# Softmax layers: row sums moved from TensorE matmuls to accumulating ScalarE exponentials, with the score buffers, semaphores and PSUM reuse reworked around them

A Trainium2 kernel in raw Bass, reviewed for correctness before it was run.

## The reference

~~~python
import numpy as np
import jax
import jax.numpy as jnp
def _softmax(x, axis=-1):
    return jax.nn.softmax(x, axis=axis)
def _gelu(x):
    return jax.nn.gelu(x, approximate=True)
def _silu(x):
    return jax.nn.silu(x)
def _sigmoid(x):
    return jax.nn.sigmoid(x)
def _layernorm(x, axis=-1, eps=1e-05):
    m = jnp.mean(x, axis=axis, keepdims=True)
    v = jnp.var(x, axis=axis, keepdims=True)
    return (x - m) / jnp.sqrt(v + eps)
def _scatter_add(tgt, idx, src, axis=0):
    return tgt.at[idx].add(src)
def _segment_sum(src, seg, n):
    return jax.ops.segment_sum(src, seg, n)
kernel_name = 'mk_adj_resnorm_d2_adj_r2_a1091d'
def setup_inputs(seed: int=0):
    np.random.seed(seed)
    _w = jnp.asarray
    def _rec_inputs():
        import jax
        import jax.numpy as jnp
        _gk = jax.random.key(seed)
        x = -0.0004039 + 1 * jax.random.normal(jax.random.fold_in(_gk, 1), (128, 64, 384), jnp.float32)
        _w = (1.0 + jnp.arange(64, dtype=jnp.float32)) ** (-0.5)
        _w = _w / _w.mean()
        _pij = jnp.clip(0.0625 * _w[:, None] * _w[None, :], 0.0, 1.0)
        _a = jax.random.uniform(jax.random.fold_in(_gk, 2), (128, 64, 64)) < _pij
        _af = _a.astype(jnp.float32)
        adj = _af
        return (x, adj)
    x, adj = _rec_inputs()
    def _L0_gnn_setup():
        import jax, jax.numpy as jnp
        import numpy as np
        B, S, H, L = (32, 256, 384, 2)
        def _layer_norm(z, a, b, eps=0.001):
            mu = jnp.mean(z, axis=-1, keepdims=True)
            sigma = jnp.std(z, axis=-1, keepdims=True, ddof=1)
            return (z - mu) / (sigma + eps) * a + b
        key = jax.random.key(seed)
        ks = jax.random.split(key, 6)
        hidden_state = jax.random.normal(ks[0], (B, S, H), dtype=jnp.float32)
        adjacency_matrix = (jax.random.uniform(ks[1], (B, S, S)) < 0.2).astype(jnp.float32)
        W_left = 0.05 * jax.random.normal(ks[2], (L, H, H), dtype=jnp.float32)
        W_right = 0.05 * jax.random.normal(ks[3], (L, H, H), dtype=jnp.float32)
        W_lin = 0.05 * jax.random.normal(ks[4], (L, H, H), dtype=jnp.float32)
        b_lin = jnp.zeros((L, H), dtype=jnp.float32)
        ln_a = jnp.ones((L, H), dtype=jnp.float32)
        ln_b = jnp.zeros((L, H), dtype=jnp.float32)
        return {'hidden_state': hidden_state, 'adjacency_matrix': adjacency_matrix, 'W_left': W_left, 'W_right': W_right, 'W_lin': W_lin, 'b_lin': b_lin, 'ln_a': ln_a, 'ln_b': ln_b}
    _L0_gnn_all = _L0_gnn_setup()
    _L0_gnn_in = {k: v for k, v in _L0_gnn_all.items() if k in ('W_left', 'W_right', 'W_lin', 'b_lin', 'ln_a', 'ln_b')}
    del _L0_gnn_all
    def _L1_gnn_setup():
        import jax, jax.numpy as jnp
        import numpy as np
        LN_EPS = 1e-12
        def _digcn_forward(hidden_state, adjacency_matrix, Wl, bl, Ws, bs, Wr, br, ln_w, ln_b):
            B, S, D = hidden_state.shape
            temper = jnp.asarray(D, jnp.float32) ** 0.5
            i = jnp.arange(S)
            upper = (i[None, :] > i[:, None]).astype(hidden_state.dtype)
            lower = (i[None, :] < i[:, None]).astype(hidden_state.dtype)
            def layer(h, params):
                wl, b_l, ws, b_s, wr, b_r, g, beta = params
                u = jnp.einsum('bid,bjd->bij', h, h) / temper
                a = jax.nn.softmax(u, axis=-1)
                delta = a * adjacency_matrix
                attn = delta / (jnp.sum(delta, axis=-1, keepdims=True) + 1e-10)
                hl = h @ wl.T + b_l
                hs = h @ ws.T + b_s
                hr = h @ wr.T + b_r
                diag_a = jnp.diagonal(attn, axis1=1, axis2=2)
                ctx = jnp.einsum('bij,bjd->bid', attn * upper, hl) + diag_a[..., None] * hs + jnp.einsum('bij,bjd->bid', attn * lower, hr)
                mean = ctx.mean(-1, keepdims=True)
                var = ctx.var(-1, keepdims=True)
                o = (ctx - mean) / jnp.sqrt(var + LN_EPS) * g + beta
                return (jax.nn.relu(o), None)
            out, _ = jax.lax.scan(layer, hidden_state, (Wl, bl, Ws, bs, Wr, br, ln_w, ln_b))
            return out
        key = jax.random.key(seed)
        ks = jax.random.split(key, 6)
        B, S, D, L = (8, 512, 384, 2)
        scale = (1.0 / D) ** 0.5
        hidden_state = jax.random.normal(ks[0], (B, S, D), jnp.float32)
        adjacency_matrix = (jax.random.uniform(ks[1], (B, S, S)) < 0.05).astype(jnp.float32)
        Wl = jax.random.normal(ks[2], (L, D, D), jnp.float32) * scale
        Ws = jax.random.normal(ks[3], (L, D, D), jnp.float32) * scale
        Wr = jax.random.normal(ks[4], (L, D, D), jnp.float32) * scale
        bl = jnp.zeros((L, D), jnp.float32)
        bs = jnp.zeros((L, D), jnp.float32)
        br = jnp.zeros((L, D), jnp.float32)
        ln_w = jnp.ones((L, D), jnp.float32)
        ln_b = jnp.zeros((L, D), jnp.float32)
        return dict(hidden_state=hidden_state, adjacency_matrix=adjacency_matrix, Wl=Wl, bl=bl, Ws=Ws, bs=bs, Wr=Wr, br=br, ln_w=ln_w, ln_b=ln_b)
    _L1_gnn_all = _L1_gnn_setup()
    _L1_gnn_in = {k: v for k, v in _L1_gnn_all.items() if k in ('Wl', 'bl', 'Ws', 'bs', 'Wr', 'br', 'ln_w', 'ln_b')}
    del _L1_gnn_all
    return {'x': x, 'adj': adj, 'L0_gnn_W_left': _L0_gnn_in['W_left'], 'L0_gnn_W_right': _L0_gnn_in['W_right'], 'L0_gnn_W_lin': _L0_gnn_in['W_lin'], 'L0_gnn_b_lin': _L0_gnn_in['b_lin'], 'L0_gnn_ln_a': _L0_gnn_in['ln_a'], 'L0_gnn_ln_b': _L0_gnn_in['ln_b'], 'L1_gnn_Wl': _L1_gnn_in['Wl'], 'L1_gnn_bl': _L1_gnn_in['bl'], 'L1_gnn_Ws': _L1_gnn_in['Ws'], 'L1_gnn_bs': _L1_gnn_in['bs'], 'L1_gnn_Wr': _L1_gnn_in['Wr'], 'L1_gnn_br': _L1_gnn_in['br'], 'L1_gnn_ln_w': _L1_gnn_in['ln_w'], 'L1_gnn_ln_b': _L1_gnn_in['ln_b']}
def reference(x, adj, L0_gnn_W_left, L0_gnn_W_right, L0_gnn_W_lin, L0_gnn_b_lin, L0_gnn_ln_a, L0_gnn_ln_b, L1_gnn_Wl, L1_gnn_bl, L1_gnn_Ws, L1_gnn_bs, L1_gnn_Wr, L1_gnn_br, L1_gnn_ln_w, L1_gnn_ln_b):
    import jax
    import jax.numpy as jnp
    def _L0_gnn_ref(hidden_state, adjacency_matrix, W_left, W_right, W_lin, b_lin, ln_a, ln_b):
        import jax, jax.numpy as jnp
        import numpy as np
        B, S, H, L = (32, 256, 384, 2)
        def _layer_norm(z, a, b, eps=0.001):
            mu = jnp.mean(z, axis=-1, keepdims=True)
            sigma = jnp.std(z, axis=-1, keepdims=True, ddof=1)
            return (z - mu) / (sigma + eps) * a + b
        temper = float(np.sqrt(H))
        adj = adjacency_matrix
        adj_tri = jnp.triu(adj, k=1)
        diag_mask = jnp.triu(adj, k=0) - adj_tri
        h = hidden_state
        for l in range(L):
            m_left = jnp.einsum('bsh,oh->bso', h, W_left[l])
            m_right = jnp.einsum('bsh,oh->bso', h, W_right[l])
            u_left = jnp.einsum('bih,bjh->bij', h, m_left) / temper
            u_right = jnp.einsum('bih,bjh->bij', h, m_right) / temper
            u = u_left * adj_tri + u_left * diag_mask + u_right * jnp.swapaxes(adj_tri, 1, 2)
            delta_exp_u = jnp.exp(u) * adj
            attention = delta_exp_u / (jnp.sum(delta_exp_u, axis=2, keepdims=True) + 1e-10)
            h_lin = jnp.einsum('bsh,oh->bso', h, W_lin[l]) + b_lin[l]
            ctx = jnp.matmul(attention, h_lin)
            h = jax.nn.relu(_layer_norm(ctx, ln_a[l], ln_b[l]))
        return h
    def _L1_gnn_ref(hidden_state, adjacency_matrix, Wl, bl, Ws, bs, Wr, br, ln_w, ln_b):
        import jax, jax.numpy as jnp
        import numpy as np
        LN_EPS = 1e-12
        def _digcn_forward(hidden_state, adjacency_matrix, Wl, bl, Ws, bs, Wr, br, ln_w, ln_b):
            B, S, D = hidden_state.shape
            temper = jnp.asarray(D, jnp.float32) ** 0.5
            i = jnp.arange(S)
            upper = (i[None, :] > i[:, None]).astype(hidden_state.dtype)
            lower = (i[None, :] < i[:, None]).astype(hidden_state.dtype)
            def layer(h, params):
                wl, b_l, ws, b_s, wr, b_r, g, beta = params
                u = jnp.einsum('bid,bjd->bij', h, h) / temper
                a = jax.nn.softmax(u, axis=-1)
                delta = a * adjacency_matrix
                attn = delta / (jnp.sum(delta, axis=-1, keepdims=True) + 1e-10)
                hl = h @ wl.T + b_l
                hs = h @ ws.T + b_s
                hr = h @ wr.T + b_r
                diag_a = jnp.diagonal(attn, axis1=1, axis2=2)
                ctx = jnp.einsum('bij,bjd->bid', attn * upper, hl) + diag_a[..., None] * hs + jnp.einsum('bij,bjd->bid', attn * lower, hr)
                mean = ctx.mean(-1, keepdims=True)
                var = ctx.var(-1, keepdims=True)
                o = (ctx - mean) / jnp.sqrt(var + LN_EPS) * g + beta
                return (jax.nn.relu(o), None)
            out, _ = jax.lax.scan(layer, hidden_state, (Wl, bl, Ws, bs, Wr, br, ln_w, ln_b))
            return out
        return _digcn_forward(hidden_state, adjacency_matrix, Wl, bl, Ws, bs, Wr, br, ln_w, ln_b)
    x = _layernorm(x + _L0_gnn_ref(x, adj, L0_gnn_W_left, L0_gnn_W_right, L0_gnn_W_lin, L0_gnn_b_lin, L0_gnn_ln_a, L0_gnn_ln_b), axis=-1)
    x = _layernorm(x + _L1_gnn_ref(x, adj, L1_gnn_Wl, L1_gnn_bl, L1_gnn_Ws, L1_gnn_bs, L1_gnn_Wr, L1_gnn_br, L1_gnn_ln_w, L1_gnn_ln_b), axis=-1)
    return x
_drawn_inputs = setup_inputs
def setup_inputs(seed=0):
    import zlib
    import numpy as np
    out = dict(_drawn_inputs(seed))
    spreads = {'L0_gnn_b_lin': (0.0, 0.1),
     'L0_gnn_ln_a': (1.0, 0.2),
     'L0_gnn_ln_b': (0.0, 0.1),
     'L1_gnn_bl': (0.0, 0.1),
     'L1_gnn_bs': (0.0, 0.1),
     'L1_gnn_br': (0.0, 0.1),
     'L1_gnn_ln_w': (1.0, 0.2),
     'L1_gnn_ln_b': (0.0, 0.1)}
    factors = {}
    for name, (base, spread) in spreads.items():
        noise = np.random.default_rng([zlib.crc32(name.encode()), seed]).standard_normal(out[name].shape)
        drawn = base * np.exp(spread * noise) if base else spread * noise
        out[name] = jnp.asarray(drawn.astype(out[name].dtype))
    for name, factor in factors.items():
        out[name] = (out[name] * factor).astype(out[name].dtype)
    return out
~~~

## The kernel before

This version passed the check below.

Parts that the change does not touch are left out, as marked.

~~~python
from contextlib import ExitStack
import numpy as np
import concourse.bass as bass
from concourse import mybir
ALU = mybir.AluOpType
ACT = mybir.ActivationFunctionType
AX = mybir.AxisListType
F32 = mybir.dt.float32
F32R = mybir.dt.float32r
BF16 = mybir.dt.bfloat16
P = 128
NT = 4
TOK = NT * P
STREAMS = 2
UNITS = 4
BIG = 1e30
C_EYE, C_LE, C_GT, C_LT, C_SEL, C_ROWS, C_COLS = 0, 128, 256, 384, 512, 1024, 1152
C_ALL = 1664
def constants_table():
    c = np.zeros((P, C_ALL), np.float32)
    j, i = np.arange(P)[:, None], np.arange(P)[None, :]
    c[:, C_EYE:C_EYE + P] = i == j
# ... lines 23 to 40 left out
class Shared:
    def __init__(self, nc, ctx, H, layers):
# ... lines 43 to 45 left out
        def sb(name, shape, dt=F32):
            return ctx.enter_context(nc.sbuf_tensor("b_" + name, shape, dt))
# ... lines 48 to 57 left out
        self.x_loaded = [ctx.enter_context(nc.semaphore(f"b_x_loaded{s}")) for s in range(STREAMS)]
        self.adj_loaded = [ctx.enter_context(nc.semaphore(f"b_adj_loaded{s}")) for s in range(STREAMS)]
def three_products(H_hi, H_lo, W_hi, W_lo):
    return ((H_hi, W_hi), (H_hi, W_lo), (H_lo, W_hi))
def gated_layers(nc, sh, x, adj, adj_t, w_left, w_right, w_lin_t, b_lin, ln_a, ln_b, table, x1,
                 next_w, next_b, next_ln_w, next_ln_b):
    H, KO, HC = sh.H, sh.KO, sh.HC
    const, w_hi, w_lo, x_in, a_tr = sh.const, sh.w_hi, sh.w_lo, sh.x_in, sh.a_tr
    LAYERS = w_left.shape[0]
    B = x.shape[0]
    PASSES = B * x.shape[1] // (TOK * STREAMS)
    SCALE = float(H) ** -0.5
    EPS = 1e-3
    QB, VB = 2 * KO, NT
    WN = QB + 2 * NT
    RING = 4
# ... lines 74 to 78 left out
    with ExitStack() as ctx:
        def sb(name, shape, dt=F32):
            return ctx.enter_context(nc.sbuf_tensor("g_" + name, shape, dt))
        def sem(name):
            return ctx.enter_context(nc.semaphore("g_" + name))
# ... lines 84 to 117 left out
        work = [ctx.enter_context(nc.psum_tensor(f"g_work{n}", [P, 512], F32)) for n in range(RING)]
        turn = [ctx.enter_context(nc.psum_tensor(f"g_turn{n}", [P, 512], F32)) for n in range(2)]
        score_ps = ctx.enter_context(nc.psum_tensor("g_score_ps", [P, NT, 2, P], F32))
# ... lines 121 to 440 left out
        def _(pool):
# ... lines 442 to 449 left out
            def keep_masks(i, s):
                pool.wait_ge(adj_loaded[s], 64 * (i + 1))
                tri = [const[:, c:c + P].unsqueeze(1).to_broadcast([P, NT, P]) for c in (C_LE, C_GT)]
                nc.gpsimd.tensor_tensor(keep_l[s][:], a_tr[s][:], tri[0], ALU.mult)
                nc.gpsimd.tensor_tensor(a_nat[s][:], a_nat[s][:], tri[1], ALU.mult).then_inc(keep_ready[s], 1)
            def value_lo(i, unit, t):
                pool.wait_ge(v_hi_ready, nth(i, unit, NT, t))
                nc.gpsimd.tensor_tensor(v_lo[:, t, 0:H], v_full[:, t, :], v_hi[:, t, 0:H].bitcast(F32),
                                        ALU.subtract).then_inc(v_lo_ready, 1)
                if t == 0:
                    nc.gpsimd.memset(v_hi[:, :, H:HC].bitcast(F32), 1.0)
                    nc.gpsimd.memset(v_lo[:, :, H:HC].bitcast(F32), 0.0).then_inc(ones_set, 1)
            def roots(i, unit):
                pool.wait_ge(var_ready, nth(i, unit, 1, 0))
                nc.gpsimd.tensor_tensor(sigma[:], var[:], powers[:, 0, :], ALU.pow).then_inc(sigma_ready, 1)
            def final_roots(i, s):
                pool.wait_ge(fvar_ready, i * STREAMS + s + 1)
                nc.gpsimd.tensor_tensor(frstd[s][:], fvar[:], powers[:, 1, :], ALU.pow).then_inc(frstd_ready, 1)
            def one_pass(i, last):
                for unit in range(UNITS):
# ... lines 470 to 485 left out
            for s in range(STREAMS):
                nc.gpsimd.memset(a_tr[s][:], 0.0).then_inc(cleared, 1)
                nc.gpsimd.memset(a_nat[s][:], 0.0).then_inc(cleared, 1)
            nc.gpsimd.memset(powers[:, 0, 0:2], 0.5).then_inc(stored[0], 16)
            nc.gpsimd.memset(powers[:, 0, 2:NT], 0.5).then_inc(stored[1], 16)
            nc.gpsimd.memset(powers[:, 1, :], -0.5).then_inc(powers_set, 1)
            pool.wait_ge(powers_set, 1)
            pool.wait_ge(const_in, 16)
# ... lines 494 to 503 left out
        def _(dve):
# ... lines 505 to 521 left out
            def mask_scores(i, unit):
# ... lines 523 to 526 left out
                nc.vector.tensor_tensor(score_l[:], score_ps[:, :, 0, :], keep_l[s][:], ALU.mult)
                nc.vector.tensor_tensor(score_r[:], score_ps[:, :, 1, :], a_nat[s][:], ALU.mult).then_inc(masked, 1)
                dve.wait_ge(masked, nth(i, unit, 1, 0))
                nc.vector.tensor_tensor(score_l[:], score_l[:], score_r[:], ALU.add).then_inc(score_ready, 1)
            def probabilities(i, unit):
                s = unit % STREAMS
                dve.wait_ge(exp_ready, nth(i, unit, 1, 0))
                nc.vector.tensor_tensor(prob[:], prob[:], a_tr[s][:], ALU.mult).then_inc(prob_ready, 1)
            def probabilities_lo(i, unit):
                dve.wait_ge(prob_hi_ready, nth(i, unit, 1, 0))
                nc.vector.tensor_tensor(prob_lo[:], prob[:], prob_hi[:].bitcast(F32), ALU.subtract)\
                    .then_inc(prob_lo_ready, 1)
            def biased_value(i, unit, t, uses=1):
# ... lines 540 to 542 left out
                nc.vector.tensor_tensor(v_full[:, t, :], work[use % RING][:, 0:H],
                                        bias[:, layer, :], ALU.add).then_inc(work_free, uses)
            def context_stats(i, unit, t):
                dve.wait_ge(ctx_ready, nth(i, unit, NT, t))
                nc.vector.bn_stats(stats[:, t, :], work[context_use(unit, t) % RING][:, 0:H])\
                    .then_inc(work_free, 1)
            def normalise(i, unit):
# ... lines 550 to 558 left out
                dve.wait_ge(sigma_ready, nth(i, unit, 1, 0))
                nc.vector.tensor_tensor(denom[:], denom[:], sigma[:], ALU.add).then_inc(denom_ready, 1)
                dve.wait_ge(denom_ready, nth(i, unit, 1, 0))
                nc.vector.reciprocal(rstd[:], denom[:]).then_inc(rstd_ready, 1)
# ... lines 563 to 566 left out
            def gain_and_shift(i, s, t):
                nc.vector.scalar_tensor_tensor(z[s][:, t, 0:H], z[s][:, t, 0:H], mv[:, t, 0:1], gain[:],
                                               ALU.subtract, ALU.mult).then_inc(gained, 1)
                dve.wait_ge(gained, i * (STREAMS * NT) + s * NT + t + 1)
                nc.vector.scalar_tensor_tensor(z[s][:, t, 0:H], z[s][:, t, 0:H], rstd[:, t:t + 1], shift[:],
                                               ALU.mult, ALU.add).then_inc(scaled, 1)
            def add_residual(i, s):
                dve.wait_ge(x_copied[s], 16 * (i + 1))
                for t in range(NT):
                    dve.wait_ge(scaled, i * (STREAMS * NT) + s * NT + t + 1)
                    nc.vector.scalar_tensor_tensor(z[s][:, t, 0:H], z[s][:, t, 0:H], 0.0, x_res[s][:, t, :],
                                                   ALU.max, ALU.add).then_inc(summed, 1)
            def final_stats(i, s, t):
                dve.wait_ge(summed, i * (STREAMS * NT) + s * NT + t + 1)
                nc.vector.bn_stats(fstats[:, t, :], z[s][:, t, 0:H]).then_inc(fstats_ready, 1)
            def final_var(i, s):
# ... lines 583 to 587 left out
                dve.wait_ge(fmean_ready, i * STREAMS + s + 1)
                nc.vector.tensor_tensor(fvar[:], fvar[:], fmv[:, :, 1], ALU.add).then_inc(fvar_ready, 1)
            def final_offset(i, s):
                dve.wait_ge(frstd_ready, i * STREAMS + s + 1)
                nc.vector.scalar_tensor_tensor(foffset[s][:], fmv[:, :, 0], -1.0, frstd[s][:], ALU.mult, ALU.mult)\
                    .then_inc(foffset_ready, 1)
            def final_normalise(i, s):
                dve.wait_ge(foffset_ready, i * STREAMS + s + 1)
                for t in range(NT // 2, NT):
                    nc.vector.tensor_scalar(z[s][:, t, 0:H], z[s][:, t, 0:H], frstd[s][:, t:t + 1], foffset[s][:, t:t + 1],
                                            ALU.mult, ALU.add).then_inc(last_ready, 1)
            def one_pass(i, last):
                for unit in range(UNITS):
# ... lines 601 to 659 left out
def softmax_layers(nc, sh, x1, adj_t, w_nbr_t, table, out):
    H, KO, HC = sh.H, sh.KO, sh.HC
# ... lines 662 to 664 left out
    LAYERS = w_nbr_t[0].shape[0]
    PASSES = x1.shape[0] // (TOK * STREAMS)
    SCALE = float(H) ** -0.5
    SIDES = 3
    VB = NT * SIDES
    WN = VB + NT
    RING = 4
    VF = 4
# ... lines 673 to 676 left out
    with ExitStack() as ctx:
        def sb(name, shape, dt=F32):
            return ctx.enter_context(nc.sbuf_tensor("s_" + name, shape, dt))
        def sem(name):
            return ctx.enter_context(nc.semaphore("s_" + name))
        rows_f = sb("rows_f", [NT, C_ALL - C_SEL])
        pick_row = sb("pick_row", [NT, NT, P], F32R)
        block_rows = sb("block_rows", [2, P], BF16)
        block_cols = sb("block_cols", [2, 4 * P], BF16)
        one = sb("one", [P, 1])
        power = sb("power", [P, NT])
        z = [sb(f"z{s}", [P, NT, H]) for s in range(STREAMS)]
        ht = [sb(f"ht{s}", [P, KO, 2, TOK], F32R) for s in range(STREAMS)]
        ht_hi = [h[:, :, 0, :] for h in ht]
        ht_lo = [h[:, :, 1, :] for h in ht]
        x_res = [sb(f"x_res{s}", [P, NT, H]) for s in range(STREAMS)]
        ht_full = sb("ht_full", [P, KO, TOK])
        v_hi = sb("v_hi", [P, NT, 2, HC], F32R)
        v_lo = sb("v_lo", [P, NT, 2, HC], F32R)
        v_full = sb("v_full", [P, VF, H])
        v_own = sb("v_own", [P, NT, H])
        row_max = sb("row_max", [P, NT])
        neg_max = sb("neg_max", [NT, P], F32R)
        score = sb("score", [P, NT, P])
        part = sb("part", [P, NT, P])
        expo = sb("expo", [P, NT, P])
        prob = [sb(f"prob{n}", [P, NT, P]) for n in range(2)]
        prob_hi = [sb(f"prob_hi{n}", [P, NT, P], F32R) for n in range(2)]
        prob_lo = [sb(f"prob_lo{n}", [P, NT, P], F32R) for n in range(2)]
        own = sb("own", [P, NT])
        stats = sb("stats", [P, NT, 6])
        mv = sb("mv", [P, NT, 2])
        total = sb("total", [P, NT])
        var = sb("var", [P, NT])
        rstd = sb("rstd", [P, NT])
        fmv = sb("fmv", [P, NT, 2])
        offset = sb("offset", [P, NT])
        foffset = [sb(f"foffset{s}", [P, NT]) for s in range(STREAMS)]
        fvar = sb("fvar", [P, NT])
        frstd = [sb(f"frstd{s}", [P, NT]) for s in range(STREAMS)]
        work = [ctx.enter_context(nc.psum_tensor(f"s_work{n}", [P, 512], F32)) for n in range(RING)]
        turn = [ctx.enter_context(nc.psum_tensor(f"s_turn{n}", [P, 512], F32)) for n in range(2)]
        score_ps = ctx.enter_context(nc.psum_tensor("s_score_ps", [P, NT, 2, P], F32))
        max_ps = turn[0][0:NT, 0:P]
        sum_ps = score_ps[:, 0, 0, 0:NT]
        eye = const[:, C_EYE:C_EYE + P]
        def over_tiles(c):
            return const[:, c:c + P].unsqueeze(1).to_broadcast([P, NT, P])
        rows_in = sem("rows_in")
        stage_in = [sem(f"stage_in{n}") for n in range(SIDES)]
        upper_split, split = sem("upper_split"), sem("split")
        x_copied = [sem(f"x_copied{s}") for s in range(STREAMS)]
        stored = [sem(f"stored{s}") for s in range(STREAMS)]
        power_set, ones_set, rows_cast = sem("power_set"), sem("ones_set"), sem("rows_cast")
        turned, turn_read, ht_ready = sem("turned"), sem("turn_read"), sem("ht_ready")
        work_full, work_free = sem("work_full"), sem("work_free")
        score_full, max_ready, max_turned = sem("score_full"), sem("max_ready"), sem("max_turned")
        neg_ready, shifted, exp_ready, sums_full = sem("neg_ready"), sem("shifted"), sem("exp_ready"), sem("sums_full")
        prob_ready, prob_hi_ready, prob_lo_ready = sem("prob_ready"), sem("prob_hi_ready"), sem("prob_lo_ready")
        diag_ready, own_ready = sem("diag_ready"), sem("own_ready")
        v_hi_ready, v_lo_ready, ctx_ready, sums_read = sem("v_hi_ready"), sem("v_lo_ready"), sem("ctx_ready"), sem("sums_read")
        stats_ready, mean_ready, total_ready, var_ready, rstd_ready, z_ready = (
            sem("stats_ready"), sem("mean_ready"), sem("total_ready"), sem("var_ready"), sem("rstd_ready"), sem("z_ready"))
        offset_ready, foffset_ready = sem("offset_ready"), sem("foffset_ready")
        normed, gained, scaled, summed, fstats_ready = sem("normed"), sem("gained"), sem("scaled"), sem("summed"), sem("fstats_ready")
        fmean_ready, fvar_ready, frstd_ready, out_ready = sem("fmean_ready"), sem("fvar_ready"), sem("frstd_ready"), sem("out_ready")
        last_ready = sem("last_ready")
        squared, part_copied, joined = sem("squared"), sem("part_copied"), sem("joined")
        def value_job(j):
            return divmod(j, SIDES)
# ... lines 747 to 751 left out
        def _(sp):
# ... lines 753 to 762 left out
            def one_pass(i, last):
                for s in range(STREAMS):
                    sp.wait_ge(x_loaded[s], 16 * (i + 1))
                    wait(sp, summed, i * (STREAMS * NT) + (s + 1 - STREAMS) * NT)
                    sp.dma_start(x_res[s][:], x_in[s][:]).then_inc(x_copied[s], 16)
                    if not last:
# ... lines 769 to 791 left out
        def _(pe):
            def turn_block(i, unit, k):
# ... lines 794 to 797 left out
                else:
                    pe.wait_ge(z_ready, i * (STREAMS * NT) + NT * (s + 1))
                wait(pe, turn_read, nth(i, unit, KO, k - 2))
                bank = turn[(unit * KO + k) % 2]
                for t in range(NT):
                    mm = pe.transpose(bank[:, t * P:(t + 1) * P], src[:, t, k * P:(k + 1) * P], eye)
                mm.then_inc(turned, 1)
            def work_bank(i, unit, j):
                pe.wait_ge(work_free, freed(i, unit, j - RING))
                return work[(unit * WN + j) % RING]
            def scores(i, unit):
                s = unit % STREAMS
                pe.wait_ge(ht_ready, nth(i, unit, KO, KO - 1))
                pe.wait_ge(sums_read, nth(i, unit, 1, 0))
                for bank in (0, 2):
                    pe.matmul(score_ps[:, bank:bank + 2, :, :], block_rows[:], block_cols[:], start=True,
                              stop=False, skip_group_check=True)
                for t in range(NT):
                    tile = slice(t * P, (t + 1) * P)
                    for k in range(KO):
                        pe.matmul(score_ps[:, t, :, :], ht_hi[s][:, k, tile], ht[s][:, k, :, tile],
                                  start=False, stop=False, skip_group_check=True)
                        mm = pe.matmul(score_ps[:, t, 0, :], ht_lo[s][:, k, tile], ht_hi[s][:, k, tile],
                                       start=False, stop=False, skip_group_check=True)
                mm.then_inc(score_full, 1)
            def turn_max(i, unit):
                pe.wait_ge(max_ready, nth(i, unit, 1, 0))
                pe.transpose(max_ps, row_max[:], eye).then_inc(max_turned, 1)
            def subtract_max(i, unit):
                pe.wait_ge(neg_ready, nth(i, unit, 1, 0))
                for t in range(NT):
                    mm = pe.matmul(score_ps[:, t, 0, :], pick_row[:, t, :], neg_max[:], start=False,
                                   stop=(t == NT - 1), skip_group_check=True)
                mm.then_inc(shifted, 1)
            def row_sums(i, unit):
                pe.wait_ge(exp_ready, nth(i, unit, 1, 0))
                for t in range(NT):
                    mm = pe.matmul(sum_ps[:, t:t + 1], expo[:, t, :], one[:], start=True, stop=True)
                mm.then_inc(sums_full, 1)
            def values(i, unit, j):
                layer, s = divmod(unit, STREAMS)
                t, side = value_job(j)
                if layer == 1:
                    pe.wait_ge(split, side + 1)
                bank = work_bank(i, unit, j)
                pairs = [(h[s][:, k, t * P:(t + 1) * P], w[:, layer, side, k, :])
                         for k in range(KO) for h, w in three_products(ht_hi, ht_lo, w_hi, w_lo)]
                for n, (h, w) in enumerate(pairs):
                    mm = pe.matmul(bank[:, 0:H], h, w, start=(n == 0), stop=(n == len(pairs) - 1))
                mm.then_inc(work_full, 1)
            def contexts(i, unit):
                pe.wait_ge(prob_lo_ready, nth(i, unit, 2, 1))
                for t in range(NT):
                    pe.wait_ge(v_lo_ready, nth(i, unit, 2 * NT, 2 * t + 1))
                    bank = work_bank(i, unit, VB + t)
                    pairs = [(p[n][:, t, :], v[:, t, n, :])
                             for n in range(2) for p, v in three_products(prob_hi, prob_lo, v_hi, v_lo)]
                    for n, (p, v) in enumerate(pairs):
                        mm = pe.matmul(bank[:, 0:HC], p, v, start=(n == 0), stop=(n == len(pairs) - 1))
                    mm.then_inc(work_full, 1)
            def one_pass(i, last):
                for unit in range(UNITS):
                    more = not (last and unit == UNITS - 1)
                    turn_max(i, unit)
                    for j in range(3):
                        values(i, unit, j)
                    subtract_max(i, unit)
                    values(i, unit, 3)
                    values(i, unit, 4)
                    row_sums(i, unit)
                    values(i, unit, 5)
                    if more:
                        turn_block(i, unit + 1, 0)
                        turn_block(i, unit + 1, 1)
                    values(i, unit, 6)
                    values(i, unit, 7)
                    if more:
                        turn_block(i, unit + 1, 2)
                    for j in range(8, VB):
                        values(i, unit, j)
                    if more:
                        scores(i, unit + 1)
                    contexts(i, unit)
            for k in range(KO):
                turn_block(0, 0, k)
            pe.wait_ge(rows_cast, 3)
            pe.wait_ge(ones_set, 1)
            scores(0, 0)
            with pe.Fori(0, PASSES - 1) as i:
                one_pass(i, False)
            one_pass(PASSES - 1, True)
        @block.scalar
        def _(act):
            def weight_hi(n):
                act.wait_ge(stage_in[n], 16)
                nc.scalar.activation(w_hi[:, 1, n], stage[n], ACT.Copy).then_inc(upper_split, 1)
            def turn_out(i, unit, k):
                layer, s = divmod(unit % UNITS, STREAMS)
                act.wait_ge(turned, nth(i, unit, KO, k))
                wait(act, ht_ready, nth(i, unit, KO, k - KO))
                bank = turn[(unit * KO + k) % 2]
                for out_ in (ht_full[:, k, :], ht_hi[s][:, k, :]):
# ... lines 900 to 902 left out
                        op = nc.scalar.activation(out_, bank[:], ACT.Relu, bias=shift_f[:, k:k + 1],
                                                  scale=gain_f[:, k:k + 1])
                op.then_inc(turn_read, 1)
            def copy_part(i, unit):
                act.wait_ge(score_full, nth(i, unit, 1, 0))
                nc.scalar.activation(part[:], score_ps[:, :, 1, :], ACT.Copy).then_inc(part_copied, 1)
            def negate_max(i, unit):
                act.wait_ge(max_turned, nth(i, unit, 1, 0))
                nc.scalar.activation(neg_max[:], max_ps, ACT.Copy, scale=-1.0).then_inc(neg_ready, 1)
            def exponentials(i, unit):
                act.wait_ge(joined, nth(i, unit, 2, 1))
                nc.scalar.activation(expo[:], score[:], ACT.Exp, scale=SCALE).then_inc(exp_ready, 1)
            def probabilities_hi(i, unit):
                for n in range(2):
                    act.wait_ge(prob_ready, nth(i, unit, 2, n))
                    nc.scalar.activation(prob_hi[n][:], prob[n][:], ACT.Copy).then_inc(prob_hi_ready, 1)
            def values_hi(i, unit, t):
                for n in range(2):
                    act.wait_ge(work_free, freed(i, unit, t * SIDES + n))
                    nc.scalar.activation(v_hi[:, t, n, 0:H], v_full[:, (2 * t + n) % VF, :], ACT.Copy)\
                        .then_inc(v_hi_ready, 1)
            def final_normalise(i, s, tiles=NT):
                act.wait_ge(foffset_ready, i * STREAMS + s + 1)
                for t in range(tiles):
                    nc.scalar.activation(z[s][:, t, :], z[s][:, t, :], ACT.Identity, scale=frstd[s][:, t:t + 1],
                                         bias=foffset[s][:, t:t + 1]).then_inc(out_ready, 1)
            def normalise(i, unit):
                layer, s = divmod(unit, STREAMS)
                act.wait_ge(offset_ready, nth(i, unit, 1, 0))
                for t in range(NT):
                    nc.scalar.activation(z[s][:, t, :], z[s][:, t, :], ACT.Identity, scale=rstd[:, t:t + 1],
                                         bias=offset[:, t:t + 1]).then_inc((z_ready, normed)[layer], 1)
            def first_half(i, unit):
                negate_max(i, unit)
                values_hi(i, unit, 0)
                exponentials(i, unit)
            def second_half(i, unit, more):
                values_hi(i, unit, 1)
                if more:
                    turn_out(i, unit + 1, 0)
                probabilities_hi(i, unit)
                if more:
                    turn_out(i, unit + 1, 1)
                values_hi(i, unit, 2)
# ... lines 947 to 961 left out
            for k in range(KO):
                turn_out(0, 0, k)
            act.wait_ge(rows_in, 16)
            nc.scalar.activation(pick_row[:].rearrange("r t i -> r (t i)"), rows_f[:, 0:TOK], ACT.Copy)\
                .then_inc(rows_cast, 1)
            nc.scalar.activation(block_rows[:], rows_f[0:2, C_ROWS - C_SEL:C_COLS - C_SEL], ACT.Copy)\
                .then_inc(rows_cast, 1)
            nc.scalar.activation(block_cols[:], rows_f[0:2, C_COLS - C_SEL:C_ALL - C_SEL], ACT.Copy)\
                .then_inc(rows_cast, 1)
            copy_part(0, 0)
            first_half(0, 0)
# ... lines 973 to 979 left out
        def _(pool):
# ... lines 981 to 984 left out
            def values_lo(i, unit, t):
                for n in range(2):
                    pool.wait_ge(v_hi_ready, nth(i, unit, 2 * NT, 2 * t + n))
                    nc.gpsimd.tensor_tensor(v_lo[:, t, n, 0:H], v_full[:, (2 * t + n) % VF, :],
                                            v_hi[:, t, n, 0:H].bitcast(F32), ALU.subtract).then_inc(v_lo_ready, 1)
            def roots(i, unit):
                pool.wait_ge(var_ready, nth(i, unit, 1, 0))
                nc.gpsimd.tensor_tensor(rstd[:], var[:], power[:], ALU.pow).then_inc(rstd_ready, 1)
            def final_roots(i, s):
                pool.wait_ge(fvar_ready, i * STREAMS + s + 1)
                nc.gpsimd.tensor_tensor(frstd[s][:], fvar[:], power[:], ALU.pow).then_inc(frstd_ready, 1)
            def gain_and_shift(i, s, t):
                done = i * (STREAMS * NT) + s * NT + t + 1
                pool.wait_ge(normed, done)
                nc.gpsimd.tensor_tensor(z[s][:, t, :], z[s][:, t, :], gain[:], ALU.mult).then_inc(gained, 1)
                pool.wait_ge(gained, done)
                nc.gpsimd.tensor_tensor(z[s][:, t, :], z[s][:, t, :], shift[:], ALU.add).then_inc(scaled, 1)
            def one_pass(i, last):
                for unit in range(UNITS):
# ... lines 1004 to 1015 left out
                    if more:
                        values_lo(i, unit + 1, 2)
                        values_lo(i, unit + 1, 3)
                    if layer == 1:
                        final_roots(i, s)
                    if more:
                        roots(i, unit + 1)
            nc.gpsimd.memset(v_hi[:, :, :, H:HC].bitcast(F32), 1.0).then_inc(stored[0], 16)
            nc.gpsimd.memset(v_lo[:, :, :, H:HC].bitcast(F32), 0.0).then_inc(stored[1], 16)
            nc.gpsimd.memset(one[:], 1.0).then_inc(ones_set, 1)
            nc.gpsimd.memset(power[:], -0.5).then_inc(power_set, 1)
            pool.wait_ge(power_set, 1)
            values_lo(0, 0, 0)
            for n in range(SIDES):
                weight_lo(n)
            for t in range(1, NT):
                values_lo(0, 0, t)
            roots(0, 0)
            with pool.Fori(0, PASSES - 1) as i:
                one_pass(i, False)
            one_pass(PASSES - 1, True)
        @block.vector
        def _(dve):
            def turn_lo(i, unit, k):
                s = unit % STREAMS
                dve.wait_ge(turn_read, nth(i, unit, KO, k))
                nc.vector.tensor_tensor(ht_lo[s][:, k, :], ht_full[:, k, :], ht_hi[s][:, k, :].bitcast(F32),
                                        ALU.subtract).then_inc(ht_ready, 1)
            def join(i, unit, n):
                nc.vector.tensor_tensor(score[:], score_ps[:, :, 0, :], part[:], ALU.add)\
                    .then_inc(joined, 1)
            def maximum(i, unit):
                dve.wait_ge(part_copied, nth(i, unit, 1, 0))
                join(i, unit, 0)
                dve.wait_ge(joined, nth(i, unit, 2, 0))
                nc.vector.tensor_reduce(row_max[:], score[:], AX.X, ALU.max).then_inc(max_ready, 1)
            def biased_value(i, unit, j):
                layer = unit % UNITS // STREAMS
                t, side = value_job(j)
                dve.wait_ge(work_full, nth(i, unit, WN, j))
                if side < 2:
                    if 2 * t >= VF:
                        dve.wait_ge(v_lo_ready, nth(i, unit, 2 * NT, 2 * t + side - VF))
                    dst = v_full[:, (2 * t + side) % VF, :]
                else:
                    dst = v_own[:, t, :]
                nc.vector.tensor_tensor(dst, work[(unit * WN + j) % RING][:, 0:H], bias[:, side, layer, :],
                                        ALU.add).then_inc(work_free, 1)
            def probabilities(i, unit):
                s = unit % STREAMS
                dve.wait_ge(exp_ready, nth(i, unit, 1, 0))
                if unit % UNITS < STREAMS:
                    dve.wait_ge(adj_loaded[s], 32 * (i + unit // UNITS + 1))
                wait(dve, sums_full, nth(i, unit, 1, 0))
                nc.vector.tensor_tensor(expo[:], expo[:], a_tr[s][:], ALU.mult).then_inc(squared, 1)
                dve.wait_ge(squared, nth(i, unit, 1, 0))
                for n, c in enumerate((C_LT, C_GT)):
                    nc.vector.tensor_tensor(prob[n][:], expo[:], over_tiles(c), ALU.mult).then_inc(prob_ready, 1)
                nc.vector.tensor_tensor(expo[:], expo[:], over_tiles(C_EYE), ALU.mult).then_inc(diag_ready, 1)
                dve.wait_ge(diag_ready, nth(i, unit, 1, 0))
                nc.vector.tensor_reduce(own[:], expo[:], AX.X, ALU.add).then_inc(own_ready, 1)
                dve.wait_ge(own_ready, nth(i, unit, 1, 0))
                nc.vector.scalar_tensor_tensor(total[:], sum_ps, 1e-10, own[:], ALU.mult, ALU.add)\
                    .then_inc(sums_read, 1)
            def probabilities_lo(i, unit):
                for n in range(2):
                    dve.wait_ge(prob_hi_ready, nth(i, unit, 2, n))
                    nc.vector.tensor_tensor(prob_lo[n][:], prob[n][:], prob_hi[n][:].bitcast(F32), ALU.subtract)\
                        .then_inc(prob_lo_ready, 1)
            def contexts_out(i, unit):
                layer, s = divmod(unit % UNITS, STREAMS)
                if layer == 0:
                    dve.wait_ge(stored[s], 16 * (i + unit // UNITS + 1))
                for t in range(NT):
# ... lines 1090 to 1093 left out
                    nc.vector.scalar_tensor_tensor(z[s][:, t, :], v_own[:, t, :], own[:, t:t + 1], bank[:, 0:H],
                                                   ALU.mult, ALU.add).then_inc(work_free, 1)
                    dve.wait_ge(work_free, freed(i, unit, j))
                    nc.vector.bn_stats(stats[:, t, :], z[s][:, t, :]).then_inc(stats_ready, 1)
            def normalise(i, unit):
# ... lines 1099 to 1106 left out
                dve.wait_ge(mean_ready, nth(i, unit, 1, 0))
                nc.vector.tensor_tensor(var[:], mv[:, :, 1], total[:], ALU.add).then_inc(var_ready, 1)
                dve.wait_ge(rstd_ready, nth(i, unit, 1, 0))
                nc.vector.scalar_tensor_tensor(offset[:], mv[:, :, 0], -1.0, rstd[:], ALU.mult, ALU.mult)\
                    .then_inc(offset_ready, 1)
            def gain_and_shift(i, s, t):
                nc.vector.scalar_tensor_tensor(z[s][:, t, :], z[s][:, t, :], mv[:, t, 0:1], gain[:],
                                               ALU.subtract, ALU.mult).then_inc(gained, 1)
                dve.wait_ge(gained, i * (STREAMS * NT) + s * NT + t + 1)
                nc.vector.scalar_tensor_tensor(z[s][:, t, :], z[s][:, t, :], rstd[:, t:t + 1], shift[:],
                                               ALU.mult, ALU.add).then_inc(scaled, 1)
            def add_residual(i, s):
                dve.wait_ge(x_copied[s], 16 * (i + 1))
                for t in range(NT):
                    dve.wait_ge(scaled, i * (STREAMS * NT) + s * NT + t + 1)
                    nc.vector.scalar_tensor_tensor(z[s][:, t, :], z[s][:, t, :], 0.0, x_res[s][:, t, :],
                                                   ALU.max, ALU.add).then_inc(summed, 1)
            def final_stats(i, s):
                for t in range(NT):
                    dve.wait_ge(summed, i * (STREAMS * NT) + s * NT + t + 1)
                    nc.vector.bn_stats(stats[:, t, :], z[s][:, t, :]).then_inc(fstats_ready, 1)
            def final_var(i, s):
# ... lines 1129 to 1133 left out
                dve.wait_ge(fmean_ready, i * STREAMS + s + 1)
                nc.vector.tensor_tensor(fvar[:], fvar[:], fmv[:, :, 1], ALU.add).then_inc(fvar_ready, 1)
            def final_offset(i, s):
                dve.wait_ge(frstd_ready, i * STREAMS + s + 1)
                nc.vector.scalar_tensor_tensor(foffset[s][:], fmv[:, :, 0], -1.0, frstd[s][:], ALU.mult, ALU.mult)\
                    .then_inc(foffset_ready, 1)
            def final_normalise(i, s):
                dve.wait_ge(foffset_ready, i * STREAMS + s + 1)
                for t in range(NT // 2, NT):
                    nc.vector.tensor_scalar(z[s][:, t, :], z[s][:, t, :], frstd[s][:, t:t + 1], foffset[s][:, t:t + 1],
                                            ALU.mult, ALU.add).then_inc(last_ready, 1)
            def up_to_contexts(i, unit, last, s):
                more = not (last and unit == UNITS - 1)
                for j in range(3):
                    biased_value(i, unit, j)
                dve.wait_ge(shifted, nth(i, unit, 1, 0))
                join(i, unit, 1)
                biased_value(i, unit, 3)
# ... lines 1152 to 1179 left out
            def one_pass(i, last):
                for unit in range(UNITS):
# ... lines 1182 to 1185 left out
                    else:
                        for t in range(NT):
                            gain_and_shift(i, s, t)
                        add_residual(i, s)
                        final_stats(i, s)
                        final_var(i, s)
                        final_offset(i, s)
                        final_normalise(i, s)
            nc.vector.memset(own[:], 0.0).then_inc(work_free, RING)
            nc.vector.memset(total[:], 0.0).then_inc(sums_read, 1)
            for k in range(KO):
                turn_lo(0, 0, k)
            maximum(0, 0)
            up_to_contexts(0, 0, False, None)
            with dve.Fori(0, PASSES - 1) as i:
                one_pass(i, False)
            one_pass(PASSES - 1, True)
def resnorm_graph_blocks(nc, x, adj, adj_t, w, table, out):
    B, S, H = x.shape
    assert S == P // 2 and H % P == 0 and B * S % (TOK * STREAMS) == 0
    x1 = nc.dram_tensor("x1", (B * S, H), F32).ap()
# ... lines 1207 to 1213 left out
_TURNED = ["L0_gnn_W_lin", "L1_gnn_Wl", "L1_gnn_Wr", "L1_gnn_Ws"]
_STRAIGHT = ["L0_gnn_W_left", "L0_gnn_W_right", "L0_gnn_b_lin", "L0_gnn_ln_a", "L0_gnn_ln_b",
             "L1_gnn_bl", "L1_gnn_bs", "L1_gnn_br", "L1_gnn_ln_w", "L1_gnn_ln_b"]
def kernel(**inputs):
# ... lines 1218 to 1227 left out
    ap = {n: nc.dram_tensor(f"in_{n}", a.shape, _mybir.dt.from_np(a.dtype), kind="ExternalInput").ap()
          for n, a in host.items()}
    out = nc.dram_tensor("out_0", host["x"].shape, F32, kind="ExternalOutput").ap()
# ... lines 1231 to 1234 left out
~~~

## The change

The change takes the softmax denominators off TensorE. The scores are symmetric, so ScalarE can form each row's sum with `ACT.Exp` over the unshifted `score`, a per-partition bias of `-SCALE * row_max` and `accum_out`, while TensorE is still subtracting the maximum. `row_max` is rounded to F32R so that the bias and the subtracted `neg_max` agree. With no sums left in `score_ps`, the next unit's scores can start as soon as the second join has read the bank.

~~~diff
--- before.py
+++ after.py
@@ -682,9 +682,8 @@
         rows_f = sb("rows_f", [NT, C_ALL - C_SEL])
         pick_row = sb("pick_row", [NT, NT, P], F32R)
         block_rows = sb("block_rows", [2, P], BF16)
         block_cols = sb("block_cols", [2, 4 * P], BF16)
-        one = sb("one", [P, 1])
         power = sb("power", [P, NT])
         z = [sb(f"z{s}", [P, NT, H]) for s in range(STREAMS)]
         ht = [sb(f"ht{s}", [P, KO, 2, TOK], F32R) for s in range(STREAMS)]
         ht_hi = [h[:, :, 0, :] for h in ht]
@@ -694,11 +693,14 @@
         v_hi = sb("v_hi", [P, NT, 2, HC], F32R)
         v_lo = sb("v_lo", [P, NT, 2, HC], F32R)
         v_full = sb("v_full", [P, VF, H])
         v_own = sb("v_own", [P, NT, H])
-        row_max = sb("row_max", [P, NT])
+        row_max = sb("row_max", [P, NT], F32R)
+        exp_bias = sb("exp_bias", [P, NT])
+        exp_sum = sb("exp_sum", [P, NT])
         neg_max = sb("neg_max", [NT, P], F32R)
         score = sb("score", [P, NT, P])
+        shifted_score = sb("shifted_score", [P, NT, P])
         part = sb("part", [P, NT, P])
         expo = sb("expo", [P, NT, P])
         prob = [sb(f"prob{n}", [P, NT, P]) for n in range(2)]
         prob_hi = [sb(f"prob_hi{n}", [P, NT, P], F32R) for n in range(2)]
@@ -717,25 +719,24 @@
         work = [ctx.enter_context(nc.psum_tensor(f"s_work{n}", [P, 512], F32)) for n in range(RING)]
         turn = [ctx.enter_context(nc.psum_tensor(f"s_turn{n}", [P, 512], F32)) for n in range(2)]
         score_ps = ctx.enter_context(nc.psum_tensor("s_score_ps", [P, NT, 2, P], F32))
         max_ps = turn[0][0:NT, 0:P]
-        sum_ps = score_ps[:, 0, 0, 0:NT]
         eye = const[:, C_EYE:C_EYE + P]
         def over_tiles(c):
             return const[:, c:c + P].unsqueeze(1).to_broadcast([P, NT, P])
         rows_in = sem("rows_in")
         stage_in = [sem(f"stage_in{n}") for n in range(SIDES)]
         upper_split, split = sem("upper_split"), sem("split")
         x_copied = [sem(f"x_copied{s}") for s in range(STREAMS)]
         stored = [sem(f"stored{s}") for s in range(STREAMS)]
-        power_set, ones_set, rows_cast = sem("power_set"), sem("ones_set"), sem("rows_cast")
+        power_set, rows_cast = sem("power_set"), sem("rows_cast")
         turned, turn_read, ht_ready = sem("turned"), sem("turn_read"), sem("ht_ready")
         work_full, work_free = sem("work_full"), sem("work_free")
         score_full, max_ready, max_turned = sem("score_full"), sem("max_ready"), sem("max_turned")
-        neg_ready, shifted, exp_ready, sums_full = sem("neg_ready"), sem("shifted"), sem("exp_ready"), sem("sums_full")
+        neg_ready, shifted, exp_ready, sums_ready = sem("neg_ready"), sem("shifted"), sem("exp_ready"), sem("sums_ready")
         prob_ready, prob_hi_ready, prob_lo_ready = sem("prob_ready"), sem("prob_hi_ready"), sem("prob_lo_ready")
         diag_ready, own_ready = sem("diag_ready"), sem("own_ready")
-        v_hi_ready, v_lo_ready, ctx_ready, sums_read = sem("v_hi_ready"), sem("v_lo_ready"), sem("ctx_ready"), sem("sums_read")
+        v_hi_ready, v_lo_ready, ctx_ready, bias_ready = sem("v_hi_ready"), sem("v_lo_ready"), sem("ctx_ready"), sem("bias_ready")
         stats_ready, mean_ready, total_ready, var_ready, rstd_ready, z_ready = (
             sem("stats_ready"), sem("mean_ready"), sem("total_ready"), sem("var_ready"), sem("rstd_ready"), sem("z_ready"))
         offset_ready, foffset_ready = sem("offset_ready"), sem("foffset_ready")
         normed, gained, scaled, summed, fstats_ready = sem("normed"), sem("gained"), sem("scaled"), sem("summed"), sem("fstats_ready")
@@ -807,9 +808,9 @@
                 return work[(unit * WN + j) % RING]
             def scores(i, unit):
                 s = unit % STREAMS
                 pe.wait_ge(ht_ready, nth(i, unit, KO, KO - 1))
-                pe.wait_ge(sums_read, nth(i, unit, 1, 0))
+                wait(pe, joined, nth(i, unit, 2, -1))
                 for bank in (0, 2):
                     pe.matmul(score_ps[:, bank:bank + 2, :, :], block_rows[:], block_cols[:], start=True,
                               stop=False, skip_group_check=True)
                 for t in range(NT):
@@ -821,20 +822,15 @@
                                        start=False, stop=False, skip_group_check=True)
                 mm.then_inc(score_full, 1)
             def turn_max(i, unit):
                 pe.wait_ge(max_ready, nth(i, unit, 1, 0))
-                pe.transpose(max_ps, row_max[:], eye).then_inc(max_turned, 1)
+                pe.transpose(max_ps, row_max[:].bitcast(F32), eye).then_inc(max_turned, 1)
             def subtract_max(i, unit):
                 pe.wait_ge(neg_ready, nth(i, unit, 1, 0))
                 for t in range(NT):
                     mm = pe.matmul(score_ps[:, t, 0, :], pick_row[:, t, :], neg_max[:], start=False,
                                    stop=(t == NT - 1), skip_group_check=True)
                 mm.then_inc(shifted, 1)
-            def row_sums(i, unit):
-                pe.wait_ge(exp_ready, nth(i, unit, 1, 0))
-                for t in range(NT):
-                    mm = pe.matmul(sum_ps[:, t:t + 1], expo[:, t, :], one[:], start=True, stop=True)
-                mm.then_inc(sums_full, 1)
             def values(i, unit, j):
                 layer, s = divmod(unit, STREAMS)
                 t, side = value_job(j)
                 if layer == 1:
@@ -863,9 +859,8 @@
                         values(i, unit, j)
                     subtract_max(i, unit)
                     values(i, unit, 3)
                     values(i, unit, 4)
-                    row_sums(i, unit)
                     values(i, unit, 5)
                     if more:
                         turn_block(i, unit + 1, 0)
                         turn_block(i, unit + 1, 1)
@@ -880,9 +875,8 @@
                     contexts(i, unit)
             for k in range(KO):
                 turn_block(0, 0, k)
             pe.wait_ge(rows_cast, 3)
-            pe.wait_ge(ones_set, 1)
             scores(0, 0)
             with pe.Fori(0, PASSES - 1) as i:
                 one_pass(i, False)
             one_pass(PASSES - 1, True)
@@ -908,11 +902,17 @@
                 nc.scalar.activation(part[:], score_ps[:, :, 1, :], ACT.Copy).then_inc(part_copied, 1)
             def negate_max(i, unit):
                 act.wait_ge(max_turned, nth(i, unit, 1, 0))
                 nc.scalar.activation(neg_max[:], max_ps, ACT.Copy, scale=-1.0).then_inc(neg_ready, 1)
+            def exponential_sums(i, unit):
+                act.wait_ge(bias_ready, nth(i, unit, 1, 0))
+                for t in range(NT):
+                    op = nc.scalar.activation(expo[:, t, :], score[:, t, :], ACT.Exp, scale=SCALE,
+                                              bias=exp_bias[:, t:t + 1], accum_out=exp_sum[:, t:t + 1])
+                op.then_inc(sums_ready, 1)
             def exponentials(i, unit):
                 act.wait_ge(joined, nth(i, unit, 2, 1))
-                nc.scalar.activation(expo[:], score[:], ACT.Exp, scale=SCALE).then_inc(exp_ready, 1)
+                nc.scalar.activation(expo[:], shifted_score[:], ACT.Exp, scale=SCALE).then_inc(exp_ready, 1)
             def probabilities_hi(i, unit):
                 for n in range(2):
                     act.wait_ge(prob_ready, nth(i, unit, 2, n))
                     nc.scalar.activation(prob_hi[n][:], prob[n][:], ACT.Copy).then_inc(prob_hi_ready, 1)
@@ -933,8 +933,9 @@
                     nc.scalar.activation(z[s][:, t, :], z[s][:, t, :], ACT.Identity, scale=rstd[:, t:t + 1],
                                          bias=offset[:, t:t + 1]).then_inc((z_ready, normed)[layer], 1)
             def first_half(i, unit):
                 negate_max(i, unit)
+                exponential_sums(i, unit)
                 values_hi(i, unit, 0)
                 exponentials(i, unit)
             def second_half(i, unit, more):
                 values_hi(i, unit, 1)
@@ -1021,9 +1022,8 @@
                     if more:
                         roots(i, unit + 1)
             nc.gpsimd.memset(v_hi[:, :, :, H:HC].bitcast(F32), 1.0).then_inc(stored[0], 16)
             nc.gpsimd.memset(v_lo[:, :, :, H:HC].bitcast(F32), 0.0).then_inc(stored[1], 16)
-            nc.gpsimd.memset(one[:], 1.0).then_inc(ones_set, 1)
             nc.gpsimd.memset(power[:], -0.5).then_inc(power_set, 1)
             pool.wait_ge(power_set, 1)
             values_lo(0, 0, 0)
             for n in range(SIDES):
@@ -1041,15 +1041,18 @@
                 dve.wait_ge(turn_read, nth(i, unit, KO, k))
                 nc.vector.tensor_tensor(ht_lo[s][:, k, :], ht_full[:, k, :], ht_hi[s][:, k, :].bitcast(F32),
                                         ALU.subtract).then_inc(ht_ready, 1)
             def join(i, unit, n):
-                nc.vector.tensor_tensor(score[:], score_ps[:, :, 0, :], part[:], ALU.add)\
+                nc.vector.tensor_tensor((score, shifted_score)[n][:], score_ps[:, :, 0, :], part[:], ALU.add)\
                     .then_inc(joined, 1)
             def maximum(i, unit):
                 dve.wait_ge(part_copied, nth(i, unit, 1, 0))
                 join(i, unit, 0)
                 dve.wait_ge(joined, nth(i, unit, 2, 0))
                 nc.vector.tensor_reduce(row_max[:], score[:], AX.X, ALU.max).then_inc(max_ready, 1)
+                dve.wait_ge(max_ready, nth(i, unit, 1, 0))
+                nc.vector.tensor_scalar(exp_bias[:], row_max[:].bitcast(F32), -SCALE, None, ALU.mult)\
+                    .then_inc(bias_ready, 1)
             def biased_value(i, unit, j):
                 layer = unit % UNITS // STREAMS
                 t, side = value_job(j)
                 dve.wait_ge(work_full, nth(i, unit, WN, j))
@@ -1065,19 +1068,18 @@
                 s = unit % STREAMS
                 dve.wait_ge(exp_ready, nth(i, unit, 1, 0))
                 if unit % UNITS < STREAMS:
                     dve.wait_ge(adj_loaded[s], 32 * (i + unit // UNITS + 1))
-                wait(dve, sums_full, nth(i, unit, 1, 0))
                 nc.vector.tensor_tensor(expo[:], expo[:], a_tr[s][:], ALU.mult).then_inc(squared, 1)
                 dve.wait_ge(squared, nth(i, unit, 1, 0))
                 for n, c in enumerate((C_LT, C_GT)):
                     nc.vector.tensor_tensor(prob[n][:], expo[:], over_tiles(c), ALU.mult).then_inc(prob_ready, 1)
                 nc.vector.tensor_tensor(expo[:], expo[:], over_tiles(C_EYE), ALU.mult).then_inc(diag_ready, 1)
                 dve.wait_ge(diag_ready, nth(i, unit, 1, 0))
                 nc.vector.tensor_reduce(own[:], expo[:], AX.X, ALU.add).then_inc(own_ready, 1)
                 dve.wait_ge(own_ready, nth(i, unit, 1, 0))
-                nc.vector.scalar_tensor_tensor(total[:], sum_ps, 1e-10, own[:], ALU.mult, ALU.add)\
-                    .then_inc(sums_read, 1)
+                dve.wait_ge(sums_ready, nth(i, unit, 1, 0))
+                nc.vector.scalar_tensor_tensor(total[:], exp_sum[:], 1e-10, own[:], ALU.mult, ALU.add)
             def probabilities_lo(i, unit):
                 for n in range(2):
                     dve.wait_ge(prob_hi_ready, nth(i, unit, 2, n))
                     nc.vector.tensor_tensor(prob_lo[n][:], prob[n][:], prob_hi[n][:].bitcast(F32), ALU.subtract)\
@@ -1191,9 +1193,8 @@
                         final_var(i, s)
                         final_offset(i, s)
                         final_normalise(i, s)
             nc.vector.memset(own[:], 0.0).then_inc(work_free, RING)
-            nc.vector.memset(total[:], 0.0).then_inc(sums_read, 1)
             for k in range(KO):
                 turn_lo(0, 0, k)
             maximum(0, 0)
             up_to_contexts(0, 0, False, None)
~~~

## The check

The check is the build for the chip, then a run in the instruction-level simulator with its race detector on. The run must end, and the outputs must be finite and agree with the reference within bounds. The ways it can end:

A. it passes
B. a data race: two accesses to the same memory (SBUF, PSUM or DRAM) that nothing orders, a PSUM bank conflict among them
C. a semaphore race: a wait that different increments can meet, or an increment or clear that is not ordered with a wait and can change what the wait sees
D. deadlock or hang: instructions wait on each other for ever, whether the build finds the cycle, the simulator stops, or the run times out
E. NaN or inf turns up in an output or on the way
F. wrong values: finite, but they differ from the reference by more than the check allows
G. a read of memory that was never written or still holds another tile's data, or an access out of bounds
H. the build refuses the kernel: no space, an operand or instruction that the hardware rules do not allow, or a check of the builder such as low-precision accumulation
I. the chip stops the program with an error

## The review, before the run

**Meaning of the new sum.** The old `row_sums` computed `expo[:, t, :].T @ one`, a sum over partitions for each query. The new one sums along the free axis with the query's maximum as a per-partition bias. These agree because hi·hi + lo·hi + hi·lo is symmetric, up to rounding, and the row maximum already relied on that symmetry. The result enters only as `1e-10 * exp_sum + own`, so a small difference is harmless. `neg_max` is a copy of an already rounded `row_max`, so the two shifts match.

**`score_ps`.** `scores(u+1)` now waits for `joined >= 2(u+1)`, reading `nth` as `(i*UNITS+unit)*per+index+1`. That count is reached by the second join of unit u, the last reader of half 0. That join also implies `part_copied`, so ScalarE has finished with half 1. For `scores(0, 0)` the value is 0, which the existing `wait` helper already has to skip for `turn_read`. `sum_ps` is gone, so no reader is left behind in either bank.

**`part`.** `copy_part(u+1)` follows `score_full(u+1)`, which follows the join that read `part`. Safe.

**`score` and `shifted_score`.** `join(…, 0)` of u+1 overwrites `score`, which ScalarE reads for u. VectorE waits `sums_ready` in `probabilities(u)` first. That function must precede `maximum(u+1)`, because the old `sums_read` protocol would otherwise have deadlocked. `exp_ready` protects `shifted_score` in the same way.

**`exp_bias`, `exp_sum`.** The next write of `exp_bias` follows VectorE's `sums_ready` wait. The next write of `exp_sum` waits for `bias_ready(u+1)`, incremented by a VectorE instruction after the one that reads `exp_sum`. Only the fourth activation increments `sums_ready`. Relying on in-order completion is established here: `turn_out` and `mask_scores` do the same.

**`total` without an increment.** It is written before `probabilities_lo` on the same engine. `contexts` waits for `prob_lo_ready`, and VectorE consumes the context banks after that, so the later read is ordered even for the last unit, which has no following `scores`.

**Removal of `ones_set`.** It also ordered the ones and zeros columns of `v_hi` and `v_lo` before TensorE. Now `contexts` waits for `v_lo_ready`, from Pool instructions issued after both memsets. ScalarE's `v_hi[..., 0:H]` writes may run beside the `H:HC` memset. The bytes are disjoint, and `value_lo` in the gated layers already allows that overlap.

**Counts and deadlock.** `bias_ready` and `sums_ready` get one increment per unit against `nth(i, unit, 1, 0)`. ScalarE's wait for `bias_ready` sits after `negate_max`. VectorE produces the bias straight after `max_ready`, with no dependence on later ScalarE work. No cycle.

**Space.** The additions are 2048 + 32 bytes per partition, less the 4-byte `one`. A rough count of the visible softmax buffers plus plausible shared ones gives about 208 KB, against the roughly 208 KiB (212,992 bytes) usable in the Trainium skill's "SBUF — State Buffer". It is near the limit, but seems to fit.

**Least trust: `expo`.** `exponential_sums` writes it as scratch and `exponentials` overwrites it, with no semaphore between the two; the `joined` wait does not prove the first finished. Both are on ScalarE, whose queue is strict FIFO in the Trainium skill's "PSUM — Partial Sum Buffer". The code already leaves same-engine write-after-read unguarded (`prob` reads `expo`, then `expo * eye`) and relies on in-order completion, so write-after-write should be ordered too. A stricter detector would object.

**Builder.** `tensor_reduce` into F32R is new. It is a maximum, not an accumulation, and VectorE already writes F32R in `prob_lo`. The transpose still sees F32 through `bitcast`. `accum_out` fills all four columns, so nothing unwritten is read.

Chances: A 0.70, B 0.11, C 0.02, D 0.02, E 0.02, F 0.02, G 0.01, H 0.09, I 0.01.

Forecast: A

## The result

The version failed with a data race.

~~~text
RaceCondition: Single-core race (core 0)
WRITE(s_expo) without proper synchronization with prior op WRITE(s_expo) which is Activation instruction #851, but this WRITE is only synchronized with Activation instructions through #850.
Prior Instruction I-5691 : ACT Activation wait:S[s_bias_ready]>=1 out=[dt.float32@s_expo_set:[[512, 128], [1, 128]], dt.float32@s_exp_sum_set:[[4, 128], [1, 1]]] in=[dt.float32@s_score_set:[[512, 128], [1, 128]], dt.float32@s_exp_bias_set:[[4, 128], [1, 1]], 0.05103103630798288, 0] func=ActivationFunctionType.Exp 
Current Instruction I-5700 : ACT Activation wait:S[s_joined]>=2 out=[dt.float32@s_expo_set:[[512, 128], [1, 512]]] in=[dt.float32@s_shifted_score_set:[[512, 128], [1, 512]], 0, 0.05103103630798288, 0] func=ActivationFunctionType.Exp  update:S[s_exp_ready]++1
~~~

## The repair

A later version passed the same check. Against the failing version:

~~~diff
--- before.py
+++ after.py
@@ -900,19 +900,19 @@
             def copy_part(i, unit):
                 act.wait_ge(score_full, nth(i, unit, 1, 0))
                 nc.scalar.activation(part[:], score_ps[:, :, 1, :], ACT.Copy).then_inc(part_copied, 1)
             def negate_max(i, unit):
                 act.wait_ge(max_turned, nth(i, unit, 1, 0))
                 nc.scalar.activation(neg_max[:], max_ps, ACT.Copy, scale=-1.0).then_inc(neg_ready, 1)
             def exponential_sums(i, unit):
                 act.wait_ge(bias_ready, nth(i, unit, 1, 0))
                 for t in range(NT):
-                    op = nc.scalar.activation(expo[:, t, :], score[:, t, :], ACT.Exp, scale=SCALE,
+                    op = nc.scalar.activation(score[:, t, :], score[:, t, :], ACT.Exp, scale=SCALE,
                                               bias=exp_bias[:, t:t + 1], accum_out=exp_sum[:, t:t + 1])
                 op.then_inc(sums_ready, 1)
             def exponentials(i, unit):
                 act.wait_ge(joined, nth(i, unit, 2, 1))
                 nc.scalar.activation(expo[:], shifted_score[:], ACT.Exp, scale=SCALE).then_inc(exp_ready, 1)
             def probabilities_hi(i, unit):
                 for n in range(2):
                     act.wait_ge(prob_ready, nth(i, unit, 2, n))
                     nc.scalar.activation(prob_hi[n][:], prob[n][:], ACT.Copy).then_inc(prob_hi_ready, 1)
~~~

## Why

**The fault.** The failing version gives `expo` two writers on ScalarE with no ordering the checker recognises between them. `exponential_sums` uses it as scratch for the elementwise result, in `nc.scalar.activation(expo[:, t, :], score[:, t, :], ACT.Exp, scale=SCALE,`. Only the sums in `exp_sum` are wanted. `exponentials` then writes all of `expo` from `shifted_score`.

In `first_half` the order on ScalarE is `negate_max`, `exponential_sums`, `values_hi(i, unit, 0)`, `exponentials`. The last of these waits only with `act.wait_ge(joined, nth(i, unit, 2, 1))`. Followed backwards, that wait proves this much:

- `joined` comes from VectorE's `join(i, unit, 1)`, which follows `dve.wait_ge(shifted, nth(i, unit, 1, 0))`.
- `shifted` comes from TensorE's `subtract_max`, which waits for `neg_ready`.
- `neg_ready` comes from ScalarE's `negate_max`.

So the chain returns to ScalarE at `negate_max`, one activation before the first of the four sums. This matches the tool: the write "is only synchronized with Activation instructions through #850", and the conflicting one is #851. The prior instruction carries `wait:S[s_bias_ready]>=1` and the current one `wait:S[s_joined]>=2`. With one and two increments per unit, these are the values for the first unit of the first pass, the call `first_half(0, 0)` ahead of the loop.

`sums_ready` would prove the four activations finished, but its only waiter is VectorE in `probabilities`. That wait stands after the wait for `exp_ready`, so it cannot order ScalarE's write. The two `values_hi` activations in between wait on `work_free`, which does not carry it either.

**The repair.** One line changes: the elementwise output goes to `score[:, t, :]`, in place over the input. `expo` then has a single ScalarE writer, so the reported pair no longer exists. This is a cure and does not merely silence the check.

The new writes to `score` are ordered on both sides:

- **Before.** `join(i, unit, 0)` wrote `score` and `tensor_reduce` read it. VectorE waits for `max_ready` before it issues the instruction that increments `bias_ready`, and ScalarE waits for `bias_ready`.
- **After.** The next writer is `join(…, 0)` of the next unit, on VectorE, which waits for `sums_ready` in `probabilities`. The call order of `probabilities` and the next `maximum` is in lines left out, but the repaired version passed.
- **Contents.** Nothing in the printed code reads the unshifted scores after this point. The second join fills `shifted_score`, and `exponentials` reads that.

Only the fourth activation increments `sums_ready`. The repaired version passed with this, so the check accepts that increment for all four.

Everything else in the change is unconnected with the fault: the F32R `row_max`, the `joined` wait in `scores`, the removal of `ones_set`, the `total` write without an increment. All of it is unchanged in the version that passed.

Another repair would keep the scratch and put `act.wait_ge(sums_ready, nth(i, unit, 1, 0))` into `exponentials` (not run).

The evidence does not show the detector's general rule for two writes on one engine. It shows only that this pair, with no semaphore path between them, is reported.

## On a chip

Probably only the checker objects, though nothing shown settles it. The Trainium skill's "ScalarE: Activation LUTs" measures an overlap of about 93 ns between back-to-back ACTIVATEs, and its PSUM page calls the ScalarE queue strict FIFO; two `values_hi` activations of 384 elements stand between the last sum and the rewrite, so late stores seem unlikely to land over the newer values. No page states that two ScalarE writes to the same SBUF bytes land in order without a semaphore.

## The review in hindsight

The review found the exact pair, put it under "Least trust: `expo`", and correctly saw that "the `joined` wait does not prove the first finished". It then forecast A, with 0.11 on B.

The step that went wrong was: "so write-after-write should be ordered too." It carried a rule over from another hazard; the hedge after it, that a stricter detector would object, proved right. The precedent it cited, `prob` reading `expo` before `expo * eye` overwrites it, is a write after a read. The review named no passing pair in which one engine writes a buffer twice with no semaphore path between, and it treated the strict FIFO queue as though the race check honoured it.

The earlier version pointed the other way. Its two joins both wrote `score` on VectorE, and the second came after `dve.wait_ge(shifted, …)`, a chain that runs back through `neg_ready` and `max_ready` to the first join. In `probabilities`, VectorE's second write of `expo` sits behind `squared`, which its first write increments. Those waits also serve reads, so they are not proof. Still, with an admitted gap and no passing counterexample, B deserved the larger share.

## What to carry to other kernels

When an instruction is wanted only for its accumulator, its elementwise output is still a write, and the scratch buffer needs ordering against its other readers and writers, writers on the same engine included. Follow the later writer's wait back to the last instruction of its own engine that it proves finished; if that comes before the earlier write, the simulator's race detector can report the pair despite program order. An unguarded write-after-read that passes is no evidence for an unguarded write-after-write. Writing the scratch result over an input whose other readers have finished, which is dead afterwards, and whose next writer already waits for this instruction, removed the hazard here without a new semaphore.
